# A change to a kernel

A Trainium2 kernel in raw Bass. Each change is traced through the code before it is run; then its result is given, and at the end why.

## The inputs

The reference program's inputs, by name, type and shape:

~~~text
L0_attn_x: float32 [1, 2048, 128]
L0_attn_ln_gamma: float32 [128]
L0_attn_ln_beta: float32 [128]
L0_attn_w_qkv: float32 [128, 384]
L0_attn_b_qkv: float32 [384]
L0_attn_w_out: float32 [128, 128]
L0_attn_b_out: float32 [128]
L0_ffn_ln1_g: float32 [128]
L0_ffn_ln1_b: float32 [128]
L0_ffn_ln2_g: float32 [128]
L0_ffn_ln2_b: float32 [128]
L0_ffn_Wq: float32 [128, 128]
L0_ffn_bq: float32 [128]
L0_ffn_Wk: float32 [128, 128]
L0_ffn_bk: float32 [128]
L0_ffn_Wv: float32 [128, 128]
L0_ffn_bv: float32 [128]
L0_ffn_Wo: float32 [128, 128]
L0_ffn_bo: float32 [128]
L0_ffn_Wr: float32 [128, 8]
L0_ffn_br: float32 [8]
L0_ffn_e_w1: float32 [8, 128, 512]
L0_ffn_e_b1: float32 [8, 512]
L0_ffn_e_w2: float32 [8, 512, 128]
L0_ffn_e_b2: float32 [8, 128]
L1_attn_W_in: float32 [128, 256]
L1_attn_conv_w: float32 [256, 1, 4]
L1_attn_conv_b: float32 [256]
L1_attn_W_x: float32 [256, 40]
L1_attn_W_dt: float32 [8, 256]
L1_attn_b_dt: float32 [256]
L1_attn_A_log: float32 [256, 16]
L1_attn_D: float32 [256]
L1_attn_W_out: float32 [256, 128]
L1_ffn_weight: float32 [128, 128]
L1_ffn_alpha: float32 [1]
L1_ffn_bias: float32 [128]
L2_attn_Wq: float32 [128, 128]
L2_attn_bq: float32 [128]
L2_attn_Wk: float32 [128, 128]
L2_attn_bk: float32 [128]
L2_attn_Wv: float32 [128, 128]
L2_attn_bv: float32 [128]
L2_attn_Wo: float32 [128, 128]
L2_attn_bo: float32 [128]
L2_attn_orf: float32 [32, 8]
L2_ffn_rW1: float32 [64, 128]
L2_ffn_rb1: float32 [64]
L2_ffn_ln_g: float32 [64]
L2_ffn_ln_b: float32 [64]
L2_ffn_rW2: float32 [8, 64]
L2_ffn_rb2: float32 [8]
L2_ffn_qW: float32 [8, 128, 128]
L2_ffn_qb: float32 [8, 128]
L2_ffn_kW: float32 [8, 128, 128]
L2_ffn_kb: float32 [8, 128]
L2_ffn_vW: float32 [8, 128, 128]
L2_ffn_vb: float32 [8, 128]
L2_ffn_oW: float32 [8, 128, 128]
L2_ffn_ob: float32 [8, 128]
L3_attn_conv_w: float32 [4, 1, 128]
L3_attn_conv_b: float32 [128]
L3_attn_Wp: float32 [128, 128]
L3_attn_bp: float32 [128]
L3_attn_Ws: float32 [128, 64]
L3_attn_bs: float32 [64]
L3_attn_A_log: float32 [64]
L3_attn_dt_log: float32 [64]
L3_attn_Wo: float32 [64, 128]
L3_attn_bo: float32 [128]
L3_ffn_W_router: float32 [128, 4]
L3_ffn_W1: float32 [4, 128, 512]
L3_ffn_b1: float32 [4, 512]
L3_ffn_Wo: float32 [512, 128]
L3_ffn_bo: float32 [128]
L3_ffn_ln_gamma: float32 [128]
L3_ffn_ln_beta: float32 [128]
~~~

## The kernel

This version passes the check below. Parts that the changes do not touch are left out, as marked.

~~~python
import concourse.bass as bass
from concourse import mybir
from contextlib import ExitStack
import numpy as np
F32 = mybir.dt.float32
BF16 = mybir.dt.bfloat16
ALU = mybir.AluOpType
ACT = mybir.ActivationFunctionType
X = mybir.AxisListType.X
P = 128
T = 2048
NT = T // P
NC = T // 512
H = 16
HD = P // H
NPAIR = H // 2
PARTS_Q = (2, 1, 0, 0, 0, 1)
NR = len(PARTS_Q)
ROWS_OF_Q = (slice(2, 5), slice(1, 6, 4), slice(0, 1))
ROWS_OF_K = (slice(0, 3), slice(4, 6), slice(3, 4))
ROWS = NR * HD
SCALE = HD ** -0.5
MASKED = -1e30
class Chain:
    def __init__(self, eng, sem):
        self.eng, self.sem, self.n = eng, sem, 0
    def __call__(self, ins):
        self.n += 1
        ins.then_inc(self.sem, 1)
        self.eng.wait_ge(self.sem, self.n)
class Core:
    def __init__(self, nc, ctx):
# ... lines 33 to 45 left out
        self.identb = sb(ctx, "identity_bf16", [P, P], BF16)
        self.ps = ctx.enter_context(nc.psum_tensor("psum", [P, 8, 512], F32))
    def sb(self, ctx, name, shape, dtype):
        return ctx.enter_context(self.nc.sbuf_tensor(f"{self.layer}{name}", shape, dtype))
    def sem(self, name):
        s = self.nc.alloc_semaphore(name=f"{self.layer}{name}")
        self.sems.append(s)
# ... lines 53 to 74 left out
        last = v.bn_stats(c.moments[:, t, :], src[:, t, :])
    link(last)
    for t in range(NT):
        last = v.bn_aggr(c.mean_var[:, t, :], c.moments[:, t, :])
# ... lines 79 to 83 left out
        last = v.tensor_scalar(dst[:, t, :], src[:, t, :], c.mean_var[:, t, 0:1], c.rstd[:, t:t + 1], ALU.subtract, ALU.mult)
# ... lines 85 to 89 left out
def transpose_tokens(c, pe, src, bank0, done, src_ready=None):
# ... lines 91 to 105 left out
def evacuate(c, act, src_bank, dst, done, first, out_ready, bias=0.0, scale=1.0):
    for k in range(NC):
        act.wait_ge(done, first + k + 1)
        c.nc.scalar.activation(dst[:, k * 512:(k + 1) * 512], c.ps[:, src_bank + k, :], ACT.Identity,
                               bias=bias, scale=scale).then_inc(out_ready, 1)
def constants(c, ins):
    nc = c.nc
    zeroed, x_loaded = c.sem("identity_zeroed"), c.sem("x_loaded")
    with nc.Block() as block:
# ... lines 115 to 119 left out
        def _(pool):
            nc.gpsimd.memset(c.ident[:, :], 0.0).then_inc(zeroed, 1)
            nc.gpsimd.memset(c.identb[:, :], 0.0).then_inc(zeroed, 1)
            pool.wait_ge(zeroed, 2)
            for m in (c.ident, c.identb):
# ... lines 125 to 127 left out
class Attention:
    def __init__(self, c, ctx):
# ... lines 130 to 133 left out
        self.kx = sb(ctx, "k_parts", [P, 2, NPAIR, T], BF16)
# ... lines 135 to 151 left out
        self.k_dram = nc.dram_tensor(f"{c.layer}k_parts_dram", [8, 2, NPAIR, HD, NR, T], BF16, kind="Internal").ap()
class AttentionConstants:
    FILLS = 3
    def __init__(self, c, at, buffers):
        self.c, self.at, self.buffers = c, at, buffers
        self.filled, self.ones_set = c.sem("attn_filled"), c.sem("attn_ones_set")
    def gpsimd(self):
        g, at = self.c.nc.gpsimd, self.at
# ... lines 160 to 162 left out
    def wait(self, eng):
        eng.wait_ge(self.filled, self.FILLS)
    def sync(self, sp):
        self.wait(sp)
        at = self.at
        ones = at.ones[:, :].unsqueeze(1).to_broadcast([3, NPAIR, T])
        for k in range(self.buffers):
            for j in range(2):
                sp.dma_start(at.kx[64 * j + ROWS:64 * j + ROWS + 3, k, :, :], ones).then_inc(self.ones_set, 16)
    def sync_end(self, sp):
        sp.wait_ge(self.ones_set, 16 * 2 * self.buffers)
def store_rows(eng, dram, part, rows, stored):
    n = len(range(NR)[rows])
    for j in range(2):
        eng.dma_start(dram[j, :, :, rows, :].rearrange("p d n t -> (p d) n t"),
                      part[64 * j:64 * j + 64, :].unsqueeze(1).to_broadcast([64, n, T])).then_inc(stored, 16)
def place_keys(at, eng, keys_placed):
    for j in range(2):
        eng.dma_start(at.kx[64 * j:64 * j + ROWS, 0, :, :], at.k_rows_dram[j].rearrange("p d r t -> (d r) p t")).then_inc(keys_placed, 16)
def store_keys(at, eng, e, parts, parts_ready, count, parts_stored):
    eng.wait_ge(parts_ready, count)
    for which, part in enumerate(parts):
        n = len(range(NR)[ROWS_OF_K[which]])
# ... lines 186 to 196 stand in the diff
    def key_tiles(self, tile, u):
        return [kt for kt in (2 * u, 2 * u + 1) if not self.causal or kt <= tile]
    def steps(self, tile):
        return tile // 2 + 1 if self.causal else NT // 2
    def chunks(self, tile):
        return tile // 4 + 1 if self.causal else NC
    def width(self, tile, chunk):
        return P * (tile % 4 + 1) if self.causal and chunk == tile // 4 else 512
    def step_base(self, tile):
        return sum(4 * self.steps(i) for i in range(tile)) if self.causal else tile * (2 * NT)
    def max_base(self, tile):
        return sum(NPAIR * self.chunks(i) for i in range(tile)) if self.causal else tile * (NPAIR * NC)
class Ring:
    BANK0, BANKS = 4, 3
    def __init__(self, span, lead, tiles, routed):
        self.span, self.lead, self.late = span, lead, 2 if span.causal else 1
        self.tiles, self.routed = tiles, routed
        self.orders = [self.fills(i) for i in range(tiles + 1)]
        self.base = [self.BANKS if routed else 0]
        for order in self.orders:
            self.base.append(self.base[-1] + len(order))
        self.size = len(self.orders[1])
        assert not routed or self.base[1] == self.size and self.size % self.BANKS == 0
    def rows_in(self, g):
        ahead, group = divmod(g + self.lead - self.late, 4)
        return group, ahead
    def due(self, i, s):
        steps = self.span.steps(i)
        g, u = s // steps, s % steps
        names = []
        if u == min(2, steps - 1):
            group, ahead = self.rows_in(g)
            if self.routed or i + ahead < self.tiles:
                names.append(f"rows{group}")
        if i > 0 and s == min(4, 4 * steps - 2):
            names.append("out")
        if self.routed and s == 12:
            names.append("q")
        if self.routed and i > 0 and s in (14, 20):
            names.append("outT" if s == 14 else "proj")
        return names
    def fills(self, i):
        if i == self.tiles:
            return [(0, 0), (0, 1), "out", "outT", "proj"] if self.routed else ["out"]
        steps = 4 * self.span.steps(i)
        order = [(0, 0), (0, 1)]
        for s in range(steps):
            if s + 1 < steps:
                order += [(s + 1, 0), (s + 1, 1)]
            order += self.due(i, s)
        return order
    def place(self, i, name):
        return self.orders[i].index(name)
    def number(self, i, n):
        return self.base[i] + n if isinstance(i, int) else i * self.size + n
    def bank(self, i, n):
        return self.BANK0 + (self.base[i] + n if isinstance(i, int) else n) % self.BANKS
    def free_when(self, i, n):
        return self.number(i, n + 1)
    def read_when(self, i, n):
        return self.number(i, n + 1 + self.BANKS)
def share(n, u, steps):
    return range(u * n // steps, (u + 1) * n // steps)
def attention_loop(c, at, lead, tri=None, routed=None):
    nc = c.nc
    G = 4
    tiles = routed.tiles if routed else NT
    span = Span(tri is not None)
    ring = Ring(span, lead, tiles, routed is not None)
    SLOTS = 3
    oT = c.ps[:, 7, :]
    def first_pass_of(i, g):
        ahead, group = divmod(g + lead, G)
        return group, i + ahead
    def exists(tile):
        return routed is not None or tile < tiles
    def each_tile(eng, body):
        if not routed:
            for i in range(tiles):
                body(i)
            return tiles
        for i in range(2 * routed.least_rounds):
            body(i)
        rounds = eng.value_load(routed.rounds[0:1, 0:1], min_val=routed.least_rounds, max_val=tiles // 2)
        for r in range(routed.least_rounds, tiles // 2):
            with eng.If(rounds > r):
                body(2 * r)
                body(2 * r + 1)
        return rounds * 2
    def kx(tile):
        return at.kx[:, tile % 2 if routed else 0]
# ... lines 288 to 290 left out
    max_loaded = [c.sem(f"attn_max_loaded{g}") for g in range(G)]
    s1_ready, s1_read = c.sem("attn_s1_ready"), c.sem("attn_s1_read")
    s2_ready, s2_read, pv_done = c.sem("attn_s2_ready"), c.sem("attn_s2_read"), c.sem("attn_pv_done")
    negm_ready, mparts_ready = c.sem("attn_negm_ready"), c.sem("attn_mparts_ready")
    first_rows_turned, first_rows_copied = c.sem("attn_first_rows_turned"), c.sem("attn_first_rows_copied")
    oT_copied, oT_filled = c.sem("attn_oT_copied"), c.sem("attn_oT_filled")
    pool_chain, rden_ready, heads_ready = c.sem("attn_pool_chain"), c.sem("attn_rden_ready"), c.sem("attn_heads_ready")
    if routed:
        k_loaded = [[c.sem(f"attn_k_loaded{k}{g}") for g in range(G)] for k in range(2)]
        v_loaded = [c.sem(f"attn_v_loaded{k}") for k in range(2)]
        last_y_stored = c.sem("attn_last_y_stored")
# ... lines 302 to 310 stand in the diff
            def load_q(tile):
                slot, loaded = tile % SLOTS, q_loaded[tile % 2]
                if routed:
                    sp.wait_ge(qparts_ready, tile + 1)
                    for j in range(2):
                        for r, which in enumerate(PARTS_Q):
                            sp.dma_start(at.q[64 * j + r:64 * j + ROWS:NR, slot, :, :],
                                         routed.qparts[64 * j:64 * j + 64, which, :]).then_inc(loaded, 16)
                else:
                    for j in range(2):
                        sp.dma_start(at.q[64 * j:64 * j + ROWS, slot, :, :],
                                     at.q_dram[j].rearrange("p d r t -> (d r) p t")[:, :, tile * P:(tile + 1) * P]).then_inc(loaded, 16)
            def load_max(g, tile):
                for j in range(2):
                    sp.dma_start(at.q[64 * j + ROWS:64 * j + ROWS + 3, tile % SLOTS, 2 * g:2 * g + 2, :],
                                 at.mrow[6 * j:6 * j + 6, g, :]).then_inc(max_loaded[g], 16)
            def load_later_max(i, g):
                group, ahead = ring.rows_in(g)
                if exists(i + ahead):
                    sp.wait_ge(s2_read, ring.read_when(i, ring.place(i, f"rows{group}")))
# ... lines 331 to 341 stand in the diff
                for g in range(G):
                    load_later_max(i, g)
                    if g == 0 and i + 2 < tiles:
                        load_q(i + 2)
            def routed_loads(i):
# ... lines 347 to 365 stand in the diff
            load_q(0)
            if routed:
# ... lines 368 to 375 stand in the diff
            for g in range(lead - ring.late):
                sp.wait_ge(first_rows_copied, g + 1)
# ... lines 378 to 392 stand in the diff
                for k in range(2):
                    sp.wait_ge(q_loaded[k], tiles // 2 * QL)
                for g in range(G):
                    sp.wait_ge(max_loaded[g], tiles * ML)
        @block.gpsimd
        def _(pool):
            g_ = nc.gpsimd
            class Link:
# ... lines 401 to 415 left out
            def split_max(g, tile):
                pool.wait_ge(negm_ready, tile * G + (g + 1))
# ... lines 418 to 429 left out
            def whole_tile(i):
                if routed:
                    routed.load_index(pool, i + 2, i % 2)
                for g in range(G):
                    group, tile = first_pass_of(i, g)
                    if routed and g == 0:
                        pool.wait_ge(routed.list_loaded, i * 16 + 48)
                        routed.gather(pool, i % 2)
                    if routed and g == 2:
                        pool.wait_ge(q_loaded[(i + 1) % 2], ((i + 1) // 2 + 1) * QL)
                        pool.wait_ge(s2_read, ring.read_when(i, ring.place(i, "q")))
                        split_q()
                    if exists(tile):
                        split_max(group, tile)
            done = each_tile(pool, whole_tile)
            if routed:
                for k in range(2):
# ... lines 447 to 456 stand in the diff
                        pe.wait_ge(k_loaded[tile % 2][g], (tile // 2 + 1) * KL)
                pair = 2 * g + pp
# ... lines 459 to 491 stand in the diff
                            if closing and not diagonal:
# ... lines 493 to 500 stand in the diff
                g, u = s // steps, s % steps
                kts = span.key_tiles(i, u)
                for kk, kt in enumerate(kts):
                    for pp in range(2):
                        for j in range(2):
                            m = 2 * pp + j
                            last = nc.tensor.matmul(oT[32 * m:32 * m + HD + 1, g * P:(g + 1) * P], vx(i)[:, kt, 4 * g + m, :],
                                                    at.prob[:, s % 4, j, kk, pp * P:(pp + 1) * P], start=kt == 0, stop=u == steps - 1 and kt == kts[-1])
                last.then_inc(pv_done, 1)
            def turn_rows(g, bank):
                return nc.tensor.transpose(c.ps[:, bank, :].bitcast(BF16)[0:12, 0:P],
                                           at.mparts[:, g, :, :, :].rearrange("p j n a -> p (j n a)"), c.identb[:, :])
            def turn_out(i, n):
                pe.wait_ge(s2_read, ring.free_when(i, n))
                pe.wait_ge(oT_copied, i + 1)
                for g in range(G):
                    last = nc.tensor.transpose(c.ps[:, ring.bank(i, n), g * P:(g + 1) * P], at.oTs[:, g * P:(g + 1) * P], c.ident[:, :])
                last.then_inc(s2_ready, 1)
            def turn_heads(i, n):
                pe.wait_ge(s2_read, ring.free_when(i, n))
                pe.wait_ge(heads_ready, i + 1)
                nc.tensor.transpose(c.ps[:, ring.bank(i, n), 0:P], c.heads[:, 0, :], c.ident[:, :]).then_inc(s2_ready, 1)
            def project(i, n, turned):
                pe.wait_ge(s2_read, ring.free_when(i, n))
                pe.wait_ge(s2_read, ring.read_when(i, turned))
                pe.wait_ge(w_out_loaded, i * 16)
                nc.tensor.matmul(c.ps[:, ring.bank(i, n), 0:P], routed.outT[:, :], routed.w_out_now[:, :], start=True, stop=True).then_inc(s2_ready, 1)
            def side_work(i, g, name):
                n = ring.place(i, name)
                if name == "out":
                    turn_out(i, n)
                elif name == "outT":
                    turn_heads(i, n)
                elif name == "proj":
                    project(i, n, ring.place(i, "outT"))
                elif name == "q":
                    pe.wait_ge(s2_read, ring.free_when(i, n))
                    pe.wait_ge(routed.gathered[i % 2], (i // 2 + 2) * 16)
                    nc.tensor.transpose(c.ps[:, ring.bank(i, n), 0:P], routed.q[:, i % 2, :], c.ident[:, :]).then_inc(s2_ready, 1)
                else:
                    group, ahead = ring.rows_in(g)
# ... lines 542 to 548 stand in the diff
                    g, u = s // steps, s % steps
                    group, tile = first_pass_of(i, g)
                    if exists(tile):
# ... lines 552 to 575 stand in the diff
                    pe.wait_ge(routed.gathered[k], 16)
                    nc.tensor.transpose(c.ps[:, ring.BANK0 + k, 0:P], routed.q[:, k, :], c.ident[:, :]).then_inc(first_q_turned, 1)
            for g in range(lead):
                for unit in range(2 * span.chunks(0)):
                    first_pass(g, unit, 0)
                if g > 0 and g - 1 < lead - ring.late:
                    if routed and g > 1:
                        pe.wait_ge(first_q_copied, 2)
# ... lines 584 to 591 stand in the diff
                pe.wait_ge(s2_read, ring.read_when(done, closed - ring.size))
            else:
                pe.wait_ge(s2_read, ring.read_when(tiles - 1, closed))
            weighted_values(before, tiles - 1)
            turn_out(done, ring.place(tiles, "out"))
            if routed:
                turn_heads(done, 3)
                project(done, 4, 3)
        @block.scalar
        def _(act):
            def probabilities(s, j, i, n):
                kts = len(span.key_tiles(i, s % span.steps(0 if routed else i)))
                act.wait_ge(s2_ready, ring.number(i, n + 1))
                if j == 0:
                    act.wait_ge(pv_done, span.step_base(i) + (s + 1))
                nc.scalar.activation(at.prob[:, s % 4, j, 0:kts, :].rearrange("p k q -> p (k q)"),
                                     c.ps[:, ring.bank(i, n), 0:kts * 2 * P], ACT.Exp, scale=SCALE).then_inc(s2_read, 1)
            def copy_out_channels(i):
                act.wait_ge(pv_done, span.step_base(i) + 4)
                nc.scalar.activation(at.oTs[:, :], oT, ACT.Copy).then_inc(oT_copied, 1)
            def empty(name, i, n):
                bank = c.ps[:, ring.bank(i, n), :]
                act.wait_ge(s2_ready, ring.number(i, n + 1))
                if name == "out":
                    act.wait_ge(heads_ready, i)
                    nc.scalar.activation(at.out[:, :, :], bank.rearrange("p (h n) -> p h n", n=32)[:, :, 0:HD + 1], ACT.Copy).then_inc(s2_read, 1)
                elif name == "outT":
                    nc.scalar.activation(routed.outT[:, :], bank[:, 0:P], ACT.Copy).then_inc(s2_read, 1)
                elif name == "proj":
                    act.wait_ge(y_stored, i * 16)
                    nc.scalar.activation(routed.y[:, :], bank[:, 0:P], ACT.Copy).then_inc(s2_read, 1)
                elif name == "q":
                    act.wait_ge(qparts_ready, i + 2)
                    nc.scalar.activation(routed.qT[:, :], bank[:, 0:P], ACT.Copy).then_inc(s2_read, 1)
                else:
                    nc.scalar.activation(at.mrow[:, int(name[4]), :], bank.bitcast(BF16)[0:12, 0:P], ACT.Copy).then_inc(s2_read, 1)
            def whole_tile(i):
                for n, name in enumerate(ring.orders[i]):
                    if isinstance(name, str):
# ... lines 631 to 637 stand in the diff
                    act.wait_ge(first_q_turned, k + 1)
                    if k:
                        act.wait_ge(qparts_ready, k)
                    nc.scalar.activation(routed.qT[:, :], c.ps[:, ring.BANK0 + k, 0:P], ACT.Copy).then_inc(first_q_copied, 1)
            for g in range(lead - ring.late):
                act.wait_ge(first_rows_turned, g + 1)
                nc.scalar.activation(at.mrow[:, g, :], c.ps[:, ring.BANK0 + 2 - g, :].bitcast(BF16)[0:12, 0:P], ACT.Copy).then_inc(first_rows_copied, 1)
            done = each_tile(act, whole_tile)
            if routed:
# ... lines 647 to 649 left out
            empty("out", done, ring.place(tiles, "out"))
            if routed:
                empty("outT", done, 3)
                empty("proj", done, 4)
        @block.vector
        def _(dve):
            v = nc.vector
            def maximum(g, unit, tile):
                chunks = span.chunks(tile)
                pp, chunk = unit // chunks, unit % chunks
                n = g * 2 * chunks + unit
                dve.wait_ge(s1_ready, span.max_base(tile) + (n + 1))
                v.tensor_reduce(at.mx[:, 4 * g + 2 * pp:4 * g + 2 * pp + 2, chunk],
                                c.ps[:, 2 * (n % 2):2 * (n % 2) + 2, 0:span.width(tile, chunk)], X, ALU.max).then_inc(s1_read, 1)
            def finish_max(g, tile):
                chunks = span.chunks(tile)
                dve.wait_ge(s1_read, span.max_base(tile) + ((g + 1) * 2 * chunks + 2))
                v.tensor_reduce(at.negm[:, 4 * g:4 * g + 4], at.mx[:, 4 * g:4 * g + 4, 0:chunks], X, ALU.max, negate=True).then_inc(negm_ready, 1)
            def divided(i, n):
                dve.wait_ge(s2_read, ring.read_when(i, n))
# ... lines 670 to 674 left out
            def whole_tile(i):
                for g in range(G):
                    group, tile = first_pass_of(i, g)
                    units = range(2 * span.chunks(tile)) if exists(tile) else []
                    for unit in units[:4]:
                        maximum(group, unit, tile)
                    if tri is None and g == 1 and i > 0:
                        divided(i, ring.place(i, "out"))
                    for unit in units[4:]:
                        maximum(group, unit, tile)
                    if exists(tile):
                        finish_max(group, tile)
                if tri is not None and i > 0:
                    divided(i, ring.place(i, "out"))
            v.memset(oT, 1.0).then_inc(oT_filled, 1)
            v.memset(at.start[:, 0:1], 0.0).then_inc(s1_read, 2)
            v.memset(at.start[:, 1:2], 0.0).then_inc(s2_read, ring.BANKS + ring.base[0])
            v.memset(at.start[:, 2:3], 0.0).then_inc(pv_done, 4)
            v.memset(at.start[:, 3:4], 0.0).then_inc(heads_ready, 1)
            v.memset(at.start[:, 4:5], 0.0).then_inc(oT_copied, 1)
            if routed:
                v.memset(at.start[:, 5:6], 0.0).then_inc(y_stored, 16)
                v.memset(at.start[:, 6:7], 0.0).then_inc(s2_ready, ring.base[0])
            for g in range(lead):
                for unit in range(2 * span.chunks(0)):
                    maximum(g, unit, 0)
                finish_max(g, 0)
            done = each_tile(dve, whole_tile)
            divided(done, ring.place(tiles, "out"))
            if not routed:
                dve.wait_ge(heads_ready, tiles + 1)
def l0_attention(c, at, ins, fixed):
    nc = c.nc
    c.layer = "l0a_"
    with ExitStack() as ctx:
# ... lines 710 to 715 left out
        pairs = [(w[:, :], ins["L0_attn_w_qkv"]), (w_out[:, :], ins["L0_attn_w_out"]),
                 (gamma[:, :], column(ins["L0_attn_ln_gamma"])), (beta[:, :], column(ins["L0_attn_ln_beta"])),
                 (bv[:, :], row_view(b_qkv[2 * P:3 * P], P)), (b_out[:, :], row_view(ins["L0_attn_b_out"], P))]
        for j in range(2):
            pairs.append((bq[64 * j:64 * j + 64, :], pair_column(b_qkv[0:P])[j]))
            pairs.append((bk[64 * j:64 * j + 64, :], pair_column(b_qkv[P:2 * P])[j]))
        attention_layer(c, at, pairs, [(1e-5, None, None), (1e-5, gamma, beta)],
# ... lines 723 to 725 left out
def attention_layer(c, at, loads, norms, wq, wk, wv, bq, bk, bv, fixed):
# ... lines 727 to 734 left out
    ps = c.ps
# ... lines 736 to 741 left out
    with nc.Block() as block:
# ... lines 743 to 766 left out
        def _(dve):
# ... lines 768 to 775 left out
            for m, bias in enumerate((bk, bq)):
                for b in range(NC):
                    dve.wait_ge(hi_ready[m], b + 1)
                    chunk = slice(b * 512, (b + 1) * 512)
# ... lines 780 to 832 left out
def add_banks(c, dve, link, into, bank0, ready):
    for b in range(4):
        sl = slice(4 * b, 4 * b + 4)
# ... lines 836 to 854 left out
def l0_ffn(c, at, ins):
# ... lines 856 to 858 left out
    with ExitStack() as ctx:
        w_out, b_out = c.sb(ctx, "w_out", [P, P], F32), c.sb(ctx, "b_out", [P, P], F32)
        with ExitStack() as actx:
# ... lines 862 to 868 left out
            for j in range(2):
                loads.append((bq[64 * j:64 * j + 64, :], pair_column(ins["L0_ffn_bq"])[j]))
                loads.append((bk[64 * j:64 * j + 64, :], pair_column(ins["L0_ffn_bk"])[j]))
            attention_layer(c, at, loads, [(1e-5, None, None), (1e-5, gamma, beta)], w[:, 0, :], w[:, 1, :], w[:, 2, :], bq, bk, bv, None)
            attention_loop(c, at, 4, tri=DiagonalMask(c, actx))
# ... lines 874 to 877 left out
        experts(c, ctx, E, ins["L0_ffn_e_w1"], lambda e: ins["L0_ffn_e_w2"][bass.ds(e, 1)], bias, mix)
# ... lines 879 to 890 left out
def l0_router(c, ctx, ins, E, mix, bias):
    nc = c.nc
    ps = c.ps
    with ExitStack() as rctx:
# ... lines 895 to 908 left out
        with nc.Block() as block:
# ... lines 910 to 950 left out
            def _(dve):
# ... lines 952 to 971 left out
                for b in range(4):
                    sl = slice(4 * b, 4 * b + 4)
                    dve.wait_ge(b2_psum, b + 1)
                    link(v.tensor_tensor(c.n[:, sl, :], c.n[:, sl, :], ps[:, 4 + b, :].rearrange("p (t d) -> p t d", t=4), ALU.add))
def experts(c, ctx, E, w1_dram, w2_of, bias, mix):
    nc = c.nc
    ps = c.ps
    F = 4
    K = 2 * NC
    with ExitStack() as ectx:
# ... lines 982 to 988 left out
        with nc.Block() as block:
            @block.sync
            def _(sp):
                def load(k, e):
                    sp.dma_start(w1[:, k, :], w1_dram[bass.ds(e, 1)].rearrange("a d f -> d (a f)")).then_inc(w_loaded[k], 16)
                    sp.dma_start(bnow[:, k, :], bias[:, bass.ds(e * F, F)]).then_inc(w_loaded[k], 16)
# ... lines 995 to 1039 left out
            def _(dve):
# ... lines 1041 to 1043 left out
                with dve.Fori(0, E // 2) as r:
                    for k in range(K):
# ... lines 1046 to 1048 left out
                        for t in range(4):
                            tile = 4 * ch + t
                            last = v.scalar_tensor_tensor(c.n[:, tile, :], ps[:, 4 + k % 2, t * P:(t + 1) * P],
                                                          mix[:, tile, bass.ds(r * 2 + e, 1)], c.n[:, tile, :], ALU.mult, ALU.add)
# ... lines 1053 to 1056 left out
    done = c.sem("residual_done")
# ... lines 1058 to 1078 left out
    link(c.nc.scalar.activation(magnitude, magnitude, ACT.Exp, scale=-1.0))
    return c.nc.scalar.activation(tail, magnitude, ACT.Ln, bias=1.0)
def l1_mamba(c, ins):
# ... lines 1082 to 1084 left out
    ps = c.ps
    dram = nc.dram_tensor("ssm_rows_dram", [2 * DS, T], F32, kind="Internal").ap()
    with ExitStack() as ctx:
# ... lines 1088 to 1093 left out
        with ExitStack() as pctx:
# ... lines 1095 to 1103 left out
            def halves(v):
                return v.rearrange("(h p) -> p h", p=P)
            loads = [(w_in[:, :], ins["L1_attn_W_in"]), (conv_w[:, :, :], ins["L1_attn_conv_w"].rearrange("(h p) a k -> p h (a k)", p=P)),
                     (conv_b[:, :], halves(ins["L1_attn_conv_b"])), (w_x[:, :, :], ins["L1_attn_W_x"].rearrange("(h p) r -> p h r", p=P)),
                     (w_dt[:, :], ins["L1_attn_W_dt"]), (b_dt[:, :], halves(ins["L1_attn_b_dt"])),
                     (a[:, :, :], ins["L1_attn_A_log"].rearrange("(h p) n -> p h n", p=P)),
                     (w_out[:, :, :], ins["L1_attn_W_out"].rearrange("(h p) d -> p h d", p=P)), (dvec[:, :], halves(ins["L1_attn_D"]))]
# ... lines 1111 to 1210 left out
class BroadcastRows:
# ... lines 1212 to 1219 left out
    def load(self, eng, k, n):
        for row, dst in zip((n, n + self.n_states), self.buffers[k]):
            eng.dma_start(dst, self.dram[bass.ds(row, 1), :].to_broadcast([P, T])).then_inc(self.loaded[k], 16)
def mamba_scan(c, ctx, rows, DS, a, dvec, delta, dx, xv):
    nc = c.nc
    ps = c.ps
    with ExitStack() as sctx:
# ... lines 1227 to 1236 left out
        with nc.Block() as block:
            @block.sync
            def _(sp):
                def load_a(k, n):
                    sp.dma_start(anow[:, k, :], a[:, :, bass.ds(n, 1)].rearrange("p h a -> p (h a)"),
# ... lines 1242 to 1312 left out
    ps = c.ps
# ... lines 1314 to 1358 left out
def l2_performer(c, ins):
    nc = c.nc
    c.layer = "l2a_"
    M, G, EPS = 32, 4, 1e-6
    W = 4 * (HD + 1)
    ps = c.ps
    with ExitStack() as ctx:
        b_out, woT = c.sb(ctx, "b_out", [P, P], F32), c.sb(ctx, "woT", [P, P], F32)
        with ExitStack() as fctx:
# ... lines 1368 to 1374 left out
            phik, phiq = c.sb(fctx, "phi_k", [P, 4, H * M], F32), c.sb(fctx, "phi_q", [P, G, T], F32)
            kv, ksum = c.sb(fctx, "kv", [P, G, 4, HD], F32), c.sb(fctx, "k_sums", [P, G, 4, HD], F32)
# ... lines 1377 to 1386 left out
            with nc.Block() as block:
# ... lines 1388 to 1406 left out
                def _(pe):
# ... lines 1408 to 1423 left out
                    def keys(t):
                        if t >= 4:
                            pe.wait_ge(pk_exp, t - 3)
                        tok = slice(t * P, (t + 1) * P)
# ... lines 1428 to 1431 left out
                    for t in range(NT):
# ... lines 1433 to 1435 left out
                        for g in range(G):
# ... lines 1437 to 1439 left out
                    def queries(k):
                        for g in range(G):
                            n = k * G + g
                            if n >= 2:
                                pe.wait_ge(pq_exp, n - 1)
                            tok = slice(k * 512, (k + 1) * 512)
                            nc.tensor.matmul(ps[:, n % 2, :], feat[:, g * P:(g + 1) * P], c.qT[:, tok], start=True, stop=False)
                            nc.tensor.matmul(ps[:, n % 2, :], minus_norm[:, g * P:(g + 1) * P], q2[:, tok], start=False, stop=True).then_inc(pq_psum, 1)
                    def attend(k):
                        pe.wait_ge(pq_ready, (k + 1) * G)
                        if k >= 2:
                            pe.wait_ge(divided, k - 1)
                        tok = slice(k * 512, (k + 1) * 512)
                        for bank, of in ((4 + k, kv), (2 + k % 2, ksum)):
                            for g in range(G):
                                last = nc.tensor.matmul(ps[32 * g:32 * g + 32, bank, :], of[:, g, :, :].rearrange("p h d -> p (h d)"),
# ... lines 1456 to 1477 left out
                def _(act):
# ... lines 1479 to 1487 left out
                    for n in range(G * NC):
                        act.wait_ge(pq_psum, n + 1)
                        nc.scalar.activation(phiq[:, n % G, (n // G) * 512:(n // G + 1) * 512], ps[:, n % 2, :], ACT.Exp).then_inc(pq_exp, 1)
                @block.vector
                def _(dve):
# ... lines 1493 to 1521 left out
                    every = own4[:, :, :].unsqueeze(1).to_broadcast([P, G, 4, HD])
                    v.tensor_tensor(kv[:, :, :, :], four[:, :, :, 0:HD], every, ALU.mult).then_inc(kv_ready, 1)
                    v.tensor_tensor(ksum[:, :, :, :], four[:, :, :, HD:HD + 1].to_broadcast([P, G, 4, HD]), every, ALU.mult).then_inc(kv_ready, 1)
# ... lines 1525 to 1530 left out
                    def add(k):
                        sl = slice(4 * k, 4 * k + 4)
# ... lines 1533 to 1536 left out
                    for k in range(NC):
                        for g in range(G):
                            n = k * G + g
# ... lines 1540 to 1549 left out
class Routed:
    def __init__(self, c, ctx, E, K):
# ... lines 1552 to 1569 left out
        self.v_dram = nc.dram_tensor("expert_v_dram", [E, P, NT, H, HD + 1], F32, kind="Internal").ap()
        self.w_out_dram = nc.dram_tensor("expert_w_out_dram", [E, P, P], F32, kind="Internal").ap()
        self.y_dram = nc.dram_tensor("expert_y_dram", [self.tiles + 1, P, P], F32, kind="Internal").ap()
    def load_index(self, pool, tile, k):
        pool.dma_start(self.index[:, k:k + 1], self.list_dram[bass.ds(tile, 1)].rearrange("a (p b) -> (a p) b", b=1)).then_inc(self.list_loaded, 16)
    def gather(self, pool, k):
        pool.indirect_dma_start(out=self.q[:, k, :], out_offset=None, in_=self.q_dram[:, :],
                                in_offset=bass.IndirectOffsetOnAxis(ap=self.index[:, k:k + 1], axis=0)).then_inc(self.gathered[k], 16)
# ... lines 1578 to 1588 left out
        attention_loop(c, at, 3, routed=rt)
        l2_collect(c, rt, gate, y_row)
def l2_router(c, ins, rt, E, K, gate, slot, row, y_row, fixed):
    nc, ps = c.nc, c.ps
    W = P // 2
    with ExitStack() as ctx:
# ... lines 1595 to 1605 left out
        before, ones = c.sb(ctx, "before", [P, P], F32), c.sb(ctx, "ones", [P, P], F32)
        counts, offset = c.sb(ctx, "tile_counts", [P, NT, E], F32), c.sb(ctx, "tile_offset", [P, NT, E], F32)
        more, tiles_of = c.sb(ctx, "more", [P, E, NT], F32), c.sb(ctx, "tiles_of", [P, E], F32)
        first, end, index = c.sb(ctx, "first_tile", [P, E], F32), c.sb(ctx, "end_tile", [P, E], F32), c.sb(ctx, "partition", [P, 1], F32)
# ... lines 1610 to 1627 left out
        with nc.Block() as block:
# ... lines 1629 to 1706 left out
            def _(dve):
# ... lines 1708 to 1755 left out
                link(v.memset(first[:, 0:1], 0.0))
                for e in range(1, E):
                    link(v.tensor_tensor(first[:, e:e + 1], first[:, e - 1:e], tiles_of[:, e - 1:e], ALU.add))
                link(v.tensor_tensor(end[:, :], first[:, :], tiles_of[:, :], ALU.add))
# ... lines 1760 to 1767 left out
                link(v.tensor_scalar(first[:, :], first[:, :], float(P), None, ALU.mult))
                link(v.tensor_tensor(offset[:, :, :], offset[:, :, :], per_column(first[:, :], E), ALU.add))
# ... lines 1770 to 1783 left out
def l2_prepare(c, at, ins, rt, slot, row):
    nc, ps = c.nc, c.ps
    E, K = rt.E, 2
    with ExitStack() as ctx:
# ... lines 1788 to 1804 left out
        with nc.Block() as block:
            def done(n, e):
                return e * n + n
            def each_expert(eng, body):
                with eng.Fori(0, E // 2) as r:
# ... lines 1810 to 1812 left out
            def _(sp):
                def load_weights(k, e):
                    for n, m in enumerate("qkvo"):
                        sp.dma_start(w[:, k, n, :], ins[f"L2_ffn_{m}W"][bass.ds(e, 1)].rearrange("e p d -> (e p) d")).then_inc(w_loaded[k], 16)
                def load_biases(k, e):
                    def vector(name):
                        return ins[name][bass.ds(e, 1)]
# ... lines 1820 to 1824 left out
                def stores(e, k, r):
                    sp.wait_ge(wT_ready, e * 3 + 3)
                    load_weights(k, (e + 2) % E)
                    sp.dma_start(rt.w_out_dram[bass.ds(e, 1)].rearrange("e p d -> (e p) d"), wT[:, k, 3, :]).then_inc(o_stored[k], 16)
                    sp.wait_ge(v_ready, done(2, e + 1))
                    sp.dma_start(rt.v_dram[bass.ds(e, 1)].rearrange("e p t h d -> (e p) (t h d)"),
                                 at.v[:, 0].rearrange("p t h d -> p (t h d)")).then_inc(v_stored, 16)
                    sp.wait_ge(q_ready, done(4, e + 1))
                    sp.dma_start(rt.q_dram[bass.ds(e * T, T), :].rearrange("(t p) d -> p t d", p=P), c.a).then_inc(q_stored, 16)
# ... lines 1834 to 1848 left out
            def _(pool):
# ... lines 1850 to 1852 left out
                pool.dma_start(rt.y_dram[used:].rearrange("i p d -> p i d"),
                               blank_y[:, :].unsqueeze(1).to_broadcast([P, rt.tiles + 1 - used, P])).then_inc(y_blanked, 16)
                pool.dma_start(rt.y_dram[0], blank_y[:, :]).then_inc(y_blanked, 16)
                pool.dma_start(rt.list_dram[:, :], blank[:, :]).then_inc(scattered, 16)
                pool.wait_ge(scattered, 16)
                for t in range(NT):
                    for k in range(K):
                        nc.gpsimd.indirect_dma_start(out=rt.list_dram.rearrange("i (p a) -> (i p) a", a=1),
                                                     out_offset=bass.IndirectOffsetOnAxis(ap=slot[:, k, t:t + 1], axis=0),
# ... lines 1862 to 1918 left out
            def _(dve):
# ... lines 1920 to 1923 left out
                def biases(e, k, r):
# ... lines 1925 to 1934 left out
                    for half in range(2):
                        dve.wait_ge(v_psum, e * 2 + (half + 1))
# ... lines 1937 to 1948 left out
def l2_collect(c, rt, gate, y_row):
# ... lines 1950 to 1953 left out
    with nc.Block() as block:
        @block.gpsimd
        def _(pool):
            for t in range(NT):
                for k in range(2):
                    nc.gpsimd.indirect_dma_start(out=y[k][:, t, :], out_offset=None, in_=rt.y_dram.rearrange("i p d -> (i p) d"),
                                                 in_offset=bass.IndirectOffsetOnAxis(ap=y_row[:, k, t:t + 1], axis=0)).then_inc(gathered[t // B], 16)
# ... lines 1961 to 1972 left out
    ps = c.ps
# ... lines 1974 to 2059 left out
    ps = c.ps
# ... lines 2061 to 2268 left out
def kernel(**inputs):
# ... lines 2270 to 2280 left out
    for i, (shape, dtype) in enumerate(_OUTS):
        dt = _mybir.dt.from_np(_np.dtype(dtype))
        outs.append(nc.dram_tensor(f"out_{i}_dram", shape, dt, kind="ExternalOutput").ap())
# ... lines 2284 to 2286 left out
~~~

## The check

Each version is built for the chip and then run in the instruction-level simulator with its race detector on. The run must end, and the outputs must be finite and agree with the reference within bounds. A version can fail by a data race, a semaphore race, a deadlock, NaN or inf, wrong values, a read of memory that it has not written, or a refusal by the build. The simulator fills memory that was never written with NaN and refuses most reads of bytes that still belong to an earlier tile.

## Change 1, to the kernel above

~~~diff
--- before.py
+++ after.py
@@ -186,11 +186,10 @@
         for j in range(2):
             eng.dma_start(at.k_dram[bass.ds(e, 1), j, :, :, ROWS_OF_K[which], :].rearrange("e p d n t -> (e p d) n t"),
                           part[64 * j:64 * j + 64, :].unsqueeze(1).to_broadcast([64, n, T])).then_inc(parts_stored, 16)
-def load_keys(c, at, eng, buf, e, g, k_loaded):
-    pairs = slice(2 * g, 2 * g + 2)
+def load_keys(at, eng, buf, e, pair, k_loaded):
     for j in range(2):
-        eng.dma_start(at.kx[64 * j:64 * j + ROWS, buf, pairs, :],
-                      at.k_dram[bass.ds(e, 1), j, pairs].rearrange("e p d r t -> (e p) (d r) t").rearrange("p r t -> r p t")).then_inc(k_loaded, 16)
+        eng.dma_start(at.kx[64 * j:64 * j + ROWS, buf, pair, :],
+                      at.k_dram[bass.ds(e, 1), j, pair].rearrange("e d r t -> (e d r) t")).then_inc(k_loaded, 16)
 class Span:
     def __init__(self, causal):
         self.causal = causal
@@ -302,9 +301,9 @@
         first_q_turned, first_q_copied = c.sem("attn_first_q_turned"), c.sem("attn_first_q_copied")
         qparts_ready, w_out_loaded, y_stored = c.sem("attn_qparts_ready"), c.sem("attn_w_out_loaded"), c.sem("attn_y_stored")
     QL = 16 * (2 * NR if routed else 2)
-    KL = 16 * 2
+    KL = 16 * 2 * 2
     ML = 16 * 2
-    VL = 16 * 2
+    VL = KL
     with nc.Block() as block:
         @block.sync
         def _(sp):
@@ -331,11 +330,16 @@
                     load_max(group, i + ahead)
             def expert(tile):
                 return sp.value_load(routed.expert_of[0:1, tile:tile + 1], min_val=0, max_val=routed.E - 1)
+            def load_pair(tile, g, pp, e):
+                load_keys(at, sp, tile % 2, e, 2 * g + pp, k_loaded[tile % 2][g])
             def load_group(tile, g, e):
-                load_keys(c, at, sp, tile % 2, e, g, k_loaded[tile % 2][g])
-            def load_values(tile, half, e):
-                sp.dma_start(at.v[:, tile % 2, 8 * half:8 * half + 8],
-                             routed.v_dram[bass.ds(e, 1), :, 8 * half:8 * half + 8].rearrange("e p t h d -> (e p) t h d")).then_inc(v_loaded[tile % 2], 16)
+                for pp in range(2):
+                    load_pair(tile, g, pp, e)
+            def load_values(tile, quarter, e):
+                sp.dma_start(at.v[:, tile % 2, 4 * quarter:4 * quarter + 4],
+                             routed.v_dram[bass.ds(e, 1), :, 4 * quarter:4 * quarter + 4].rearrange("e p t h d -> (e p) t h d")).then_inc(v_loaded[tile % 2], 16)
+            def after_step(i, s):
+                sp.wait_ge(s2_read, ring.read_when(i, ring.place(i, (s, 1))))
             def load_w_out(e):
                 sp.dma_start(routed.w_out_now[:, :], routed.w_out_dram[bass.ds(e, 1)].rearrange("e p d -> (e p) d")).then_inc(w_out_loaded, 16)
             def tile_loads(i):
@@ -347,19 +351,20 @@
                 this, following, e = expert(i), expert(i + 1), expert(i + 2)
                 for g in range(G):
                     load_later_max(i, g)
+                    keys_of = (i + 1, 3, following) if g == 0 else (i + 2, g - 1, e)
+                    load_pair(keys_of[0], keys_of[1], 0, keys_of[2])
+                    after_step(i, 8 * g + 5)
                     if g == 0:
-                        load_group(i + 1, 3, following)
-                    else:
-                        load_group(i + 2, g - 1, e)
-                    if g == 1 or g == 2:
                         sp.wait_ge(pv_done, span.step_base(i) + 4)
-                        load_values(i + 1, g - 1, following)
+                    load_values(i + 1, g, following)
                     if g == 3:
                         load_q(i + 2)
-                        if i > 0:
-                            sp.wait_ge(s2_read, ring.read_when(i, ring.place(i, "proj")))
-                            sp.dma_start(routed.y_dram[i], routed.y[:, :]).then_inc(y_stored, 16)
-                            load_w_out(this)
+                    after_step(i, 8 * g + 7)
+                    load_pair(keys_of[0], keys_of[1], 1, keys_of[2])
+                    if g == 3 and i > 0:
+                        sp.wait_ge(s2_read, ring.read_when(i, ring.place(i, "proj")))
+                        sp.dma_start(routed.y_dram[i], routed.y[:, :]).then_inc(y_stored, 16)
+                        load_w_out(this)
             if routed:
                 first, second = expert(0), expert(1)
                 load_group(0, 0, first)
@@ -368,8 +373,8 @@
                 for g in range(1, G):
                     load_group(0, g, first)
                 load_w_out(first)
-                for half in range(2):
-                    load_values(0, half, first)
+                for quarter in range(4):
+                    load_values(0, quarter, first)
                 for g in range(G - 1):
                     load_group(1, g, second)
             load_q(1)
@@ -378,15 +383,17 @@
                 load_max(g, 0)
             done = each_tile(sp, routed_loads if routed else tile_loads)
             if routed:
+                pieces_ahead, pieces_placed = (done + 2) * (KL // 2), done * (KL // 2)
+                sp.wait_ge(y_stored, done * 16)
+                for g in range(G):
+                    sp.wait_ge(max_loaded[g], done * ML + (ML if g < 2 else 0))
+                for k in range(2):
+                    sp.wait_ge(v_loaded[k], pieces_placed if k else pieces_ahead)
+                    for g in range(G):
+                        sp.wait_ge(k_loaded[k][g], pieces_placed if k and g == 3 else pieces_ahead)
                 for k in range(2):
                     sp.wait_ge(q_loaded[k], done * (QL // 2) + QL)
-                    sp.wait_ge(v_loaded[k], done * (VL // 2) + (1 - k) * VL)
-                    for g in range(G):
-                        sp.wait_ge(k_loaded[k][g], done * (KL // 2) + (0 if k and g == 3 else KL))
-                for g in range(G):
-                    sp.wait_ge(max_loaded[g], done * ML + (ML if g < 2 else 0))
                 sp.wait_ge(s2_read, ring.read_when(done, 4))
-                sp.wait_ge(y_stored, done * 16)
                 sp.dma_start(routed.y_dram[bass.ds(done, 1)].rearrange("a p d -> (a p) d"), routed.y[:, :]).then_inc(last_y_stored, 16)
                 sp.wait_ge(last_y_stored, 16)
             else:
@@ -447,10 +454,10 @@
                     pool.wait_ge(routed.gathered[k], done * 8 + 16)
         @block.tensor
         def _(pe):
-            def first_pass(g, unit, tile):
+            def first_pass(g, unit, tile, halves=(0, 1)):
                 chunks = span.chunks(tile)
                 pp, chunk = unit // chunks, unit % chunks
-                if unit == 0:
+                if unit == 0 and 1 in halves:
                     if g == 0:
                         pe.wait_ge(q_loaded[tile % 2], (tile // 2 + 1) * QL)
                     if routed:
@@ -459,33 +466,33 @@
                 n = g * 2 * chunks + unit
                 width = span.width(tile, chunk)
                 diagonal = tri is not None and chunk == chunks - 1
-                pe.wait_ge(s1_read, span.max_base(tile) + (n + 1))
-                for j in range(2):
+                if 1 in halves:
+                    pe.wait_ge(s1_read, span.max_base(tile) + (n + 1))
+                for j in halves:
                     last = nc.tensor.matmul(c.ps[:, 2 * (n % 2) + j, 0:width], at.q[64 * j:64 * j + ROWS, tile % SLOTS, pair, :],
                                             kx(tile)[64 * j:64 * j + ROWS, pair, chunk * 512:chunk * 512 + width],
                                             start=True, stop=not diagonal)
                 if diagonal:
-                    for j in range(2):
+                    for j in halves:
                         last = nc.tensor.matmul(c.ps[:, 2 * (n % 2) + j, width - P:width], c.identb[:, :], tri.query[:, :], start=False, stop=True)
-                last.then_inc(s1_ready, 1)
-            def second_pass(s, i):
+                if 0 in halves:
+                    last.then_inc(s1_ready, 1)
+            def second_pass(s, halves, i):
                 steps = span.steps(i)
                 g, u = s // steps, s % steps
-                if u == 0:
+                if u == 0 and 0 in halves:
                     pe.wait_ge(max_loaded[g], i * ML + ML)
                 kts = span.key_tiles(i, u)
                 diagonal = tri is not None and i in kts
-                bank = []
-                for j in range(2):
-                    n = ring.place(i, (s, j))
-                    pe.wait_ge(s2_read, ring.free_when(i, n))
-                    bank.append(ring.bank(i, n))
+                place = [ring.place(i, (s, j)) for j in range(2)]
+                for j in halves:
+                    pe.wait_ge(s2_read, ring.free_when(i, place[j]))
                 for kk, kt in enumerate(kts):
                     for pp in range(2):
                         pair = 2 * g + pp
                         opening, closing = kk == 0 and pp == 0, kt == kts[-1] and pp == 1
-                        for j in range(2):
-                            last = nc.tensor.matmul(c.ps[:, bank[j], (2 * kk + pp) * P:(2 * kk + pp + 1) * P],
+                        for j in halves:
+                            last = nc.tensor.matmul(c.ps[:, ring.bank(i, place[j]), (2 * kk + pp) * P:(2 * kk + pp + 1) * P],
                                                     kx(i)[64 * j:64 * j + ROWS + 3, pair, kt * P:(kt + 1) * P],
                                                     at.q[64 * j:64 * j + ROWS + 3, i % SLOTS, pair, :],
                                                     start=opening or not diagonal, stop=not diagonal)
@@ -493,8 +500,8 @@
                                 last.then_inc(s2_ready, 1)
                 if diagonal:
                     kk = len(kts) - 1
-                    for j in range(2):
-                        nc.tensor.matmul(c.ps[:, bank[j], 2 * kk * P:(2 * kk + 2) * P], c.identb[:, :],
+                    for j in halves:
+                        nc.tensor.matmul(c.ps[:, ring.bank(i, place[j]), 2 * kk * P:(2 * kk + 2) * P], c.identb[:, :],
                                          tri.key[:, :].unsqueeze(1).to_broadcast([P, 2, P]), start=False, stop=True).then_inc(s2_ready, 1)
             def weighted_values(s, i):
                 steps = span.steps(i)
@@ -542,7 +549,7 @@
                     pe.wait_ge(s2_read, ring.free_when(i, n))
                     pe.wait_ge(mparts_ready, (i + ahead) * G + (group + 1))
                     turn_rows(group, ring.bank(i, n)).then_inc(s2_ready, 1)
-            def whole_tile(i):
+            def causal_tile(i):
                 steps = span.steps(i)
                 last_step = G * steps - 1
                 for s in range(G * steps):
@@ -552,24 +559,47 @@
                         for unit in share(2 * span.chunks(tile), u, steps):
                             first_pass(group, unit, tile)
                     if s < last_step:
-                        second_pass(s + 1, i)
+                        second_pass(s + 1, (0, 1), i)
                     for name in ring.due(i, s):
                         side_work(i, g, name)
                     if s == last_step and exists(i + 1):
-                        second_pass(0, i + 1)
+                        second_pass(0, (0, 1), i + 1)
                     if s == 0 and i > 0:
                         before = G * span.steps(i - 1) - 1
                         pe.wait_ge(s2_read, ring.read_when(i - 1, ring.place(i - 1, (before, 1))))
                         weighted_values(before, i - 1)
                     if s == 2:
                         pe.wait_ge(oT_copied, i + 1)
-                        if routed:
-                            pe.wait_ge(v_loaded[i % 2], (i // 2 + 1) * VL)
                         pe.wait_ge(s2_read, ring.read_when(i, ring.place(i, (0, 1))))
                         weighted_values(0, i)
                     if s >= 2:
                         pe.wait_ge(s2_read, ring.read_when(i, ring.place(i, (s - 1, 1))))
                         weighted_values(s - 1, i)
+            def values_of(s, i):
+                pe.wait_ge(s2_read, ring.read_when(i, ring.place(i, (s, 1))))
+                weighted_values(s, i)
+            def full_tile(i):
+                for s in range(2 * NT):
+                    g = s // (NT // 2)
+                    group, tile = first_pass_of(i, g)
+                    if s == 0 and i > 0:
+                        values_of(2 * NT - 1, i - 1)
+                    if s == 2:
+                        pe.wait_ge(oT_copied, i + 1)
+                        if routed:
+                            pe.wait_ge(v_loaded[i % 2], (i // 2 + 1) * VL)
+                        values_of(0, i)
+                    if s >= 2:
+                        values_of(s - 1, i)
+                    for j in range(2):
+                        if exists(tile):
+                            first_pass(group, s % (NT // 2), tile, (1 - j,))
+                        if s + 1 < 2 * NT:
+                            second_pass(s + 1, (j,), i)
+                    for name in ring.due(i, s):
+                        side_work(i, g, name)
+                    if s + 1 == 2 * NT and exists(i + 1):
+                        second_pass(0, (0, 1), i + 1)
             pe.wait_ge(oT_filled, 1)
             if routed:
                 for k in range(2):
@@ -584,8 +614,8 @@
                     pe.wait_ge(mparts_ready, g)
                     turn_rows(g - 1, ring.BANK0 + 3 - g).then_inc(first_rows_turned, 1)
             pe.wait_ge(first_rows_copied, lead - ring.late)
-            second_pass(0, 0)
-            done = each_tile(pe, whole_tile)
+            second_pass(0, (0, 1), 0)
+            done = each_tile(pe, causal_tile if tri else full_tile)
             before = G * span.steps(tiles - 1) - 1
             closed = ring.place(tiles - 1, (before, 1))
             if routed:
@@ -631,7 +661,7 @@
                         empty(name, i, n)
                     else:
                         probabilities(name[0], name[1], i, n)
-                    if name == (1, 1) and i > 0:
+                    if name == ((1, 1) if tri else (0, 1)) and i > 0:
                         copy_out_channels(i)
             if routed:
                 for k in range(2):
~~~

### Trace

1. The hunks in order.
 - `load_keys`: one pair per DMA pair; writes `at.kx[64j:64j+48, buf, pair, :]` from `k_dram`.
 - Constants: `KL` 32 to 64, `VL` 32 to 64.
 - Loader: `load_pair`, quarter `load_values`, `after_step`; `routed_loads` reordered.
 - Prologue: four value quarters.
 - Tail: waits reordered, `pieces_ahead`, `pieces_placed`.
 - `first_pass` and `second_pass` take `halves`, with conditional waits and increments.
 - `whole_tile` becomes `causal_tile` and `full_tile`.
 - Scalar: `copy_out_channels` moves to after (0,1) when `tri` is None.

2. Shapes of `load_keys`. `k_dram` is [8,2,NPAIR,HD,NR,T]. Indexing `[ds(e,1), j, pair]` leaves e,d,r,t; rearranged it is (1·8·6)=48 by 2048. The destination is 48 partitions by 2048. Strides: d steps 6T, r steps T, so the merge is uniform. The partition is d·6+r, as in the old `(d r)`. This closes.

3. Key counts. Each pair issues two DMAs, 32; a group is two pairs, 64 = `KL`. PE waits `(tile//2+1)*KL`. Could a later tile's first pair fill the count? Tile i+2's pair 0 comes after tile i's complete group in issue, on the same semaphore. Tile i+2 loads start after s2_read waits showing that the previous use of that buffer finished, which needed the previous count in full. That closes if the buffer-release waits hold.

4. Release of keys. For tile i, g=0: group 3 of buffer (i+1)%2, last used by second passes of tile i-1, steps 24..31. `load_later_max(i,0)` has `rows_in(0)`: lead 3, late 1, divmod(2,4) gives group 2, ahead 0; it waits for `read_when(i, place("rows2"))`, due at s=2. By then Scalar has emptied (0,*) of tile i, which follows PE's step 31 of i-1. For g=1: rows_in gives divmod(3,4), group 3, ahead 0, due at u=2, s=10. Key load is (i+2, 0): buffer i%2, group 0, used by second passes s=0..7 of tile i. The rows3 copy follows (7,1). First pass of group 0 for tile i is long past. This closes. g=2: rows0, ahead 1, s=18; group 1 ended at 15. g=3: s=26; group 2 ended at 23. Close.

5. Does `max_loaded` still match? `rows{group}` of tile i+ahead writes `at.q[..., tile%3, 2g:2g+2]` as before. The old loop loaded in the same order, so only time changes. The second pass of step 8 needs group 1 max. Initial: lead-late=2, groups 0 and 1. At g=0 group 2 is loaded, needed at step 16. PE reaches step 16 inside s=15.

6. Deadlock of the loader. After g=0, it waits for step 5 then step 7, then at g=1 for rows3 at s=10. What does PE need? First pass during trip g: `first_pass_of(i,0)` = divmod(3,4) → group 3, tile i. For g=0 PE needs k_loaded group 3 of tile i. Which load? `keys_of=(i+1,3)` at trip i, so tile i group 3 was issued in tile i-1's g=0. For g=1: group 0 tile i+1, loaded as (i'+2, 0) with i'=i-1, g=1. Fine. Tile 0: all four groups in the prologue. Tile 1: groups 0..2 in the prologue, group 3 in trip 0. Close.
 Group g=3, pair 1 of (i+2,2) is issued after `after_step(i, 31)`. Step 31 is emptied by Scalar after PE's second_pass(31) in s=30. PE needs nothing from this pair until tile i+1, g=3. No cycle there.

7. Values. For tile i, `load_values(i+1, g, following)` writes `at.v[:, (i+1)%2, quarter]`. The buffer last held tile i-1's values; its readers are weighted_values of i-1, the final one, step 31, run at s=0 of tile i. The guard is `pv_done >= step_base(i)+4` before the g=0 quarter. Initial pv_done is 4, so step_base(i)+4 = 32i+4 is all steps of tiles before i. This covers PE's last read. Which dimension is the quarter? `kx(tile)` and `at.v[:, tile%2, ...]` with `"e p t h d"` and old slices of 8 over t: quarters of 4 give 16. Four DMAs of 16 = 64 = VL. PE waits VL at s==2 of tile i+1; the last quarter goes at g=3 of tile i, after step 29. `load_q(i+2)` also waits `qparts_ready >= i+3`.

8. `load_q(i+2)` at g=3. qparts comes from Pool's `split_q` at g==2 of its own tile i, needing `read_when(i,"q")` at s=12. q slot (i+2)%3 was last read by tile i-1. The old code also issued it at g==3, now later after step 29. PE waits q_loaded only at group 0 of tile i+2, reached at tile i+1, g=1. Close. Pool at i waits for q_loaded[(i+1)%2] count (i+1)//2+1, tile i+1's, loaded in trip i-1.

9. `proj` guard: y_stored. Order after pair 1 is harmless; proj is due s=20, already past. `load_w_out(this)` follows `read_when(proj)`. PE's project(i+1) waits w_out_loaded (i+1)*16: prologue 16 plus trips i≥1; i=1 needs 16, as before.

10. PE halves. `first_pass` halves (1,) then (0,): j=1 goes first with waits, j=0 increments. s1_read n+1 with initial 2 covers both banks. Step s runs unit s%8, 2·chunks=8 units. The `last` of half 0 completes after half 1's matmul, in PE order. `if unit == 0 and 1 in halves` puts waits in the first half. Diagonal only for causal, with (0,1). The prologue default runs both.
 `second_pass(s+1,(0,))` then `(1,)`: each half waits its own free slot. Opening and closing per half bump s2_ready once, for j=0 first. Ring order (s+1,0),(s+1,1), then due names: matches, since first passes increment s1_ready only. Row tiles: half j spans partitions 64j..64j+50, j=0 lying in row tiles 0-63, j=1 in 64-127. Banks: first pass 2(n%2)+j among 0-3; second pass 4-6. Within one bank only one row group writes at once; the interleave pairs first pass half 1 with second pass half 0 in different banks.

11. `values_of` moved before the passes in `full_tile`. At s≥2, values_of(s-1) waits `read_when(i, place((s-1,1)))`, i.e. Scalar emptied step s-1. PE issued second_pass(s-1) in trip s-2. Good. Scalar's probabilities(s,0) waits pv_done ≥ step_base+s+1; with initial 4 that means steps through s-4 done: satisfied by PE before. At s=0, values_of(31, i-1): second pass of 31 was issued in s=30 of i-1. Good. For s=2: oT_copied ≥ i+1.

12. `copy_out_channels(i)` at (0,1): waits pv_done ≥ 32i+4, i.e. all of tile i-1. Scalar sits after (0,1). PE executes values_of(31,i-1) at s=0; it needs Scalar's (31,1) read, earlier. second_pass(0,i) was issued at the end of i-1. So Scalar's wait is met, and PE s=0 proceeds with second_pass(1,·), needing bank frees. Place (1,0)=2: `free_when` = number 3, bank reads three fills earlier, before (0,0): met. Place 3 needs (0,0) read: met. No cycle. Does `copy_out_channels` read oT before tile i's values_of(0) writes? PE waits oT_copied at s=2. It reads bank 7 after pv_done; safe.

 `at.oTs` overwrite: its previous reader is turn_out(i-1), on PE. Scalar has since consumed "out" of i-1 by s2_ready. Closed. Then out at s=4: oT_copied i+1 satisfied.

13. The unrouted full tile, lead unknown in `l0_attention`: `tri` None, tiles 16, `ring.due` "out" at min(4, 30)=4. Last tile: `s+1==32 and exists(i+1)` false. After the loop `weighted_values(before, tiles-1)`, preceded by `read_when(tiles-1, closed)`. Matches. For kx, group rows are placed by earlier blocks.
 At `s=31`, due names at u=7: none. The old order did side work before second_pass(0,i+1); retained.

14. `after_step(i,...)` in `routed_loads` occurs, for the later tiles inside the `If` body, with i static. `ring.place(i,(31,1))` exists in orders. `read_when` adds BANKS: number = base+n+1+3; initial s2_read is BANKS+base[0]; consistent with others. The `after_step` waits are monotone.

15. Tail. `done` is a register expression. `pieces_ahead=(done+2)*32`. Buffer 0 keys with done even: trips load tiles up to done+1 for groups 0-2; buffer-0 tiles number done/2+1, times 64 = (done+2)*32. Buffer 1: same for g<3; group 3 of tile done+1 is not loaded: done/2·64 = done·32. Buffer 0 group 3: tile `done` loaded, (done/2+1)·64. Values: buffer 0 includes tile `done`; buffer 1 done/2. All match. `(done+2)*(KL // 2)` multiplies an expression by a constant, as `done * (QL // 2) + QL` did. Sharing such expressions across waits on one engine after the branches is straightforward.

16. Semaphore race question: k_loaded waited by PE while pair 1's increments continue: on trip i g=1, (i+2,0) pieces start after PE passed the tile i group 0 wait. A k_loaded wait by PE for tile i+2 sits at tile i+1. Two pieces of one tile share it with the full-count wait. For v_loaded, tile i+1's increments begin after the pv_done wait, hence after PE waited for i-1's. Closed.

17. Forecast: the riskiest access is the quarter load into `at.v`, closed by `sp.wait_ge(pv_done, span.step_base(i) + 4)`, and the earlier oT copy, closed by the same count on Scalar. No fault emerges; a pass is expected, with residual doubt over left-out lines.

Verdict before the run: it passes the check (chance of passing: 83 in 100).

### Result

The version passed the check. It also gave the right result on a Trainium2 chip.

## Why change 1 passed

A near version failed with a data race:

~~~text
PsumBankConflict: PSUM bank conflict (core 0): Activation READ(psum) and the earlier PE WRITE(psum) both use PSUM bank 6, partitions 0-31, and nothing orders them: the earlier instruction is PE instruction #108 and engine Activation is only synchronized with PE instructions through #103.
Prior Instruction I-1220 :  PE Matmult out=[dt.float32@psum_set+3456:[[4096, 128], [1, 128]]] in=[dt.bfloat16@q_parts_set+128:[[3072, 51], [1, 128]], dt.bfloat16@k_parts_set+2432:[[32768, 51], [1, 128]]] start_tensor_calc=True stop_tensor_calc=True tile_size=(64, 128) tile_position=(0, 0)  update:S[l0a_attn_s2_ready]++1
[cut]
~~~

From that version to this one:

~~~diff
--- before.py
+++ after.py
@@ -458,5 +458,5 @@
                 chunks = span.chunks(tile)
                 pp, chunk = unit // chunks, unit % chunks
-                if unit == 0 and 0 in halves:
+                if unit == 0 and 1 in halves:
                     if g == 0:
                         pe.wait_ge(q_loaded[tile % 2], (tile // 2 + 1) * QL)
@@ -467,5 +467,5 @@
                 width = span.width(tile, chunk)
                 diagonal = tri is not None and chunk == chunks - 1
-                if 0 in halves:
+                if 1 in halves:
                     pe.wait_ge(s1_read, span.max_base(tile) + (n + 1))
                 for j in halves:
@@ -476,5 +476,5 @@
                     for j in halves:
                         last = nc.tensor.matmul(c.ps[:, 2 * (n % 2) + j, width - P:width], c.identb[:, :], tri.query[:, :], start=False, stop=True)
-                if 1 in halves:
+                if 0 in halves:
                     last.then_inc(s1_ready, 1)
             def second_pass(s, halves, i):
@@ -594,7 +594,7 @@
                     for j in range(2):
                         if exists(tile):
-                            first_pass(group, s % (NT // 2), tile, (j,))
+                            first_pass(group, s % (NT // 2), tile, (1 - j,))
                         if s + 1 < 2 * NT:
-                            second_pass(s + 1, (1 - j,), i)
+                            second_pass(s + 1, (j,), i)
                     for name in ring.due(i, s):
                         side_work(i, g, name)
~~~

The easiest place to break was the order of the two halves in `full_tile`. Scalar walks `ring.orders[i]`, where `(s + 1, 0)` precedes `(s + 1, 1)`, and waits only for a count, `act.wait_ge(s2_ready, ring.number(i, n + 1))`. The count does not say which half closed, so the PE must close j=0 first. `second_pass(s + 1, (j,), i)` with j running 0, 1 does that, and the Trainium skill's PSUM page says matmuls complete in program order.

The near version had `second_pass(s + 1, (1 - j,), i)`. The message's write fits tile 0, step 1, half 0: offset 3456 is 6*512+384, bank 6, and 2432 is 2048+384, pair 1 and key tile 3; tile position (0, 0) is half 0. Place 2 needs `s2_ready` 3, and the increment of half 1 supplied it. PE #103 is five instructions before #108, which matches half 1's closing matmul followed by one first-pass matmul and four of half 0. Scalar could then read bank 6 while half 0 was being written.

This version swaps the first pass instead. Its `s1_ready` counts once per unit, for both banks, so either half may go first, provided the waits sit in the half issued first and the increment in the half issued last; in `full_tile` these are now half 1 and half 0.

The trace in hindsight. The forecast was right. Step 10 decided it: `s2_ready` rises "for j=0 first", which "matches" the ring order; the near version breaks exactly that. Recounted: 64 per key group and per value tile, `pv_done` 32i+4, and the tail's (done+2)*32 and done*32 all agree with the code.

Step 15 guessed that sharing the `done` expressions across waits is straightforward, and step 13 leaned on a left-out lead and on keys placed by earlier blocks. The simulator pass settles the build, race and deadlock doubts for the checker; the right result on the chip is shown by its own run. No chip run of the near version is shown.

To carry over. When a change splits or swaps the halves of work that feed one counting semaphore, check that the producer closes buffers in the order in which the consumer's counts name them; a count raised once for both halves allows either order only if its waits precede both and its increment follows both.
